# A change to a kernel

A Trainium2 kernel in raw Bass. Each change is traced through the code before it is run; then its result is given, and at the end why.

## The inputs

From the reference program:

~~~python
kernel_name = 'mk_flamingo_gated_d2_seqx_r8_5a30d8'
~~~

The reference program's inputs, by name, type and shape:

~~~text
x: float32 [4, 256, 256]
ctx_2048: float32 [4, 256, 256]
g_xattn: float32 [2]
g_ffn: float32 [2]
L0_xattn_Wq: float32 [256, 256]
L0_xattn_bq: float32 [256]
L0_xattn_Wkv: float32 [256, 512]
L0_xattn_bkv: float32 [512]
L0_xattn_Wp: float32 [256, 256]
L0_xattn_bp: float32 [256]
L0_ffn_router_weight: float32 [32, 256]
L0_ffn_e_bias: float32 [32]
L0_ffn_Wg: float32 [32, 176, 256]
L0_ffn_Wu: float32 [32, 176, 256]
L0_ffn_Wd: float32 [32, 256, 176]
L0_ffn_sWg: float32 [352, 256]
L0_ffn_sWu: float32 [352, 256]
L0_ffn_sWd: float32 [256, 352]
L1_ffn_gate_w: float32 [256, 32]
L1_ffn_wg: float32 [32, 256, 96]
L1_ffn_wu: float32 [32, 256, 96]
L1_ffn_wd: float32 [32, 96, 256]
L1_ffn_sg: float32 [256, 192]
L1_ffn_su: float32 [256, 192]
L1_ffn_sd: float32 [192, 256]
~~~

## The kernel

This version passes the check below. Parts that the changes do not touch are left out, as marked.

~~~python
from contextlib import ExitStack
import concourse.bass as bass
from concourse import mybir
F32 = mybir.dt.float32
F16 = mybir.dt.float16
BF16 = mybir.dt.bfloat16
I32 = mybir.dt.int32
U32 = mybir.dt.uint32
ALU = mybir.AluOpType
ACT = mybir.ActivationFunctionType
AX = mybir.AxisListType
P = 128
T = 1024
NT = T // P
# ... lines 15 to 41 left out
TOP = (8, 6)
BLOCKS = tuple((T * k + EXPERTS * (P - 1)) // P for k in TOP)
# ... lines 44 to 55 left out
def build(nc, a):
    ctx = ExitStack()
    with ctx:
# ... lines 59 to 91 left out
        stats = sb("stats", [P, NT, 6])
        mv = sb("mv", [P, NT, 2])
        rstd = sb("rstd", [P, NT])
# ... lines 95 to 138 left out
        before = sb("before", [P, P])
# ... lines 140 to 143 left out
        y_dram = [nc.dram_tensor(f"y_dram{i}", (T * TOP[i] + Y_RING * P, D), F32, kind="Internal").ap() for i in range(2)]
# ... lines 145 to 199 left out
        def norm_stats(dve, step, t, done, n=2):
            for i in range(t, t + n):
                last = dve.bn_stats(stats[:, i, :], x[:, i, :])
            step(last)
            for i in range(t, t + n):
                last = dve.bn_aggr(mv[:, i, :], stats[:, i, :])
            last.then_inc(done, 1)
        def norm_rstd(pool, step, t, turn, stats_ready, done, spread=1.0, n=2):
            at = slice(t, t + n)
            pool.wait_ge(stats_ready, turn + 1)
            pool.tensor_scalar(shift[:, at], mv[:, at, 0], -1.0, None, ALU.mult)
            step(pool.tensor_scalar(rstd[:, at], mv[:, at, 1], spread, spread * EPS, ALU.mult, ALU.add))
            step(pool.tensor_tensor(rstd[:, at], rstd[:, at], half[:, at], ALU.pow))
            pool.tensor_tensor(shift[:, at], shift[:, at], rstd[:, at], ALU.mult).then_inc(done, 1)
        def norm_apply(act, t, turn, rstd_ready, done, n=2):
            act.wait_ge(rstd_ready, turn + 1)
            for i in range(t, t + n):
                act.activation(xn[:, i, :], x[:, i, :], ACT.Identity, bias=shift[:, i:i + 1],
                               scale=rstd[:, i:i + 1]).then_inc(done, 1)
        c1 = {n: sem("c1_" + n) for n in (
            "dve", "pool", "ident", "stats", "rstd", "xn", "k_ps", "k_sb", "v_ps", "v_sb", "x_ps", "x_sb", "q_ps", "q_sb",
# ... lines 221 to 245 left out
        with nc.Block() as block:
# ... lines 247 to 267 left out
            def _(pool):
# ... lines 269 to 277 left out
                for u in range(NT // 2):
                    norm_rstd(pool, step, 2 * u, u, c1["stats"], c1["rstd"])
# ... lines 280 to 298 left out
                for layer in range(2):
                    k = TOP[layer]
# ... lines 301 to 306 left out
            def _(act):
# ... lines 308 to 315 left out
                norm_apply(act, 0, 0, c1["rstd"], c1["xn"])
                norm_apply(act, 2, 1, c1["rstd"], c1["xn"])
                act.wait_ge(ld["b"], 80)
                v_out(0)
                norm_apply(act, 4, 2, c1["rstd"], c1["xn"])
# ... lines 321 to 323 left out
                norm_apply(act, 6, 3, c1["rstd"], c1["xn"])
# ... lines 325 to 348 left out
            def _(dve):
                step = Chain(dve, c1["dve"])
                dve.wait_ge(ld["x"], 16)
                for u in range(NT // 2):
                    norm_stats(dve, step, 2 * u, c1["stats"])
# ... lines 354 to 492 left out
        SHARED = (3, 2)
        SUMMED_ON_PE = (1, 4, 7)
        GATE_SCALE = (2.5, 1.0)
        STEPS = HEADS0 * NT
# ... lines 497 to 501 left out
        for layer in range(2):
            for t in range(NT):
                units += [(layer, "shared", t, part) for part in range(SHARED[layer])]
            units += [(layer, "routed", b, 0) for b in range(BLOCKS[layer])]
        FIRST = (0, NT * SHARED[0] + BLOCKS[0])
        LAST = (FIRST[1], len(units))
        def routed(q):
            return units[q][1] == "routed"
# ... lines 510 to 512 left out
        def unit_of_block(n):
            layer = n >= BLOCKS[0]
            return FIRST[layer] + NT * SHARED[layer] + n - layer * BLOCKS[0]
        def ends(q):
            layer, kind, _, part = units[q]
            return kind == "routed" or part == SHARED[layer] - 1
# ... lines 519 to 526 left out
        def y_read(i):
            q = items[i]
            if routed(q):
                return cf["y_sb"], sum(1 for j in items[:i + 1] if routed(j))
            return cf["x_sh"], sum(1 for j in items[:i + 1] if not routed(j))
# ... lines 532 to 544 left out
        def scatters(layer, u):
            return [(k, t) for k in range(TOP[layer]) for t in (2 * u, 2 * u + 1)]
        c2 = {n: sem("c2_" + n) for n in ("max", "scores", "exp", "p16", "out_ps", "rden", "osb", "q_ps", "q")}
        pT_in = [sem(f"c2_pT_in{i}") for i in range(PT_RING)]
        cn = [{n: sem(f"cn{i}_" + n) for n in ("stats", "rstd", "xn")} for i in range(3)]
# ... lines 550 to 560 left out
        cf = {n: sem("cf_" + n) for n in (
            "xT_ps", "xT_sb", "g_ps", "s", "h", "hT_ps", "hT_sb", "down", "y_ps", "y_sb", "x_sh", "idx", "half", "pe_sum", "sum")}
        cx = {n: sem("cx_" + n) for n in (
            "scores", "bias", "exp", "rs", "pT_ps", "pT_a", "pT_d", "out_ps", "inv", "out", "x")}
# ... lines 565 to 577 left out
        with nc.Block() as block:
            @block.sync
            def _(sp):
                def turn(s):
                    sp.wait_ge(c2["p16"], s + 1)
                    if s >= PT_RING:
                        sp.wait_ge(c2["out_ps"], s - PT_RING + 1)
# ... lines 585 to 615 left out
                def blocks_in(layer):
                    sp.wait_ge(cp["tab"], layer + 1)
                    table = table_of(layer, 0)
                    sp.wait_ge(scattered[layer], 16 * NT * TOP[layer])
# ... lines 620 to 623 left out
                def sums_in(layer, t):
                    k = TOP[layer]
# ... lines 626 to 633 left out
                for s in range(STEPS):
                    turn(s)
                    if s in SHARED_AT:
                        sp.wait_ge(c2["q_ps"], SHARED_AFTER)
                        part = SHARED_AT.index(s)
                        sp.dma_start(sw[:, part, :], wffn[0][part]).then_inc(cw["shared"], 16)
                    if s in W_AT:
                        sp.wait_ge(c2["scores"], STEPS // 2)
                        tiles_in(0, 16 + W_AT.index(s), 1, gu0[0])
                sp.wait_ge(c2["scores"], STEPS)
                for first in (0, 4, 8, 12, 24, 28, 32, 36, 40):
                    if first == 32:
                        sp.wait_ge(c2["out_ps"], STEPS)
# ... lines 647 to 672 left out
            def _(pe):
                def scores(s):
                    t, head = step_at(s)
                    if t and head % 8 == 0:
                        pe.wait_ge(c2["q"], 2 * t - 1 + head // 8)
                    if s >= S_RING:
                        pe.wait_ge(c2["exp"], s - S_RING + 1)
# ... lines 680 to 682 left out
                    last.then_inc(c2["scores"], 1)
                def attend(s):
                    t, head = step_at(s)
                    if head == 0 and t >= 1:
                        pe.wait_ge(c2["osb"], t)
# ... lines 688 to 693 left out
                    last.then_inc(c2["out_ps"], 1)
                def q_transposed(j):
                    pe.wait_ge(c2["q"], j)
                    if j >= 10:
                        pe.wait_ge(cp["ranked"], j // 2 - 4)
                    q_tile_turned(pe, bank16(1, BF16), 1 + j // 2, j % 2 * 8, 8).then_inc(c2["q_ps"], 1)
                def o_transposed(u):
                    pe.wait_ge(c2["osb"], 2 * u + 2)
                    if u < 3:
                        pe.wait_ge(c2["q"], 10 + 2 * u)
                    if u == NT // 2 - 1:
                        pe.wait_ge(c2["exp"], STEPS)
                    elif u > 0:
                        pe.wait_ge(cp["ranked"], u)
                    ps = bank(post_bank(0, u))
                    for k in range(KD):
                        for i in range(2):
                            last = pe.transpose(ps[:, k * D + i * P:k * D + (i + 1) * P],
                                                osb[:, (2 * u + i) % TH, k * P:(k + 1) * P], ident[:, :])
                    last.then_inc(cp["o_ps"], 1)
# ... lines 714 to 721 left out
                def x_transposed(layer, u):
                    pe.wait_ge(cn[2 * layer]["xn"], 2 * u + 2)
# ... lines 724 to 756 left out
                def x_block_transposed(q):
                    layer, _, b, _ = units[q]
                    n = block_no(q)
                    slot = b % XS_RING
                    pe.wait_ge(xs_in[slot], 16 * ring_turn(layer, b, XS_RING))
                    if b == 0:
                        pe.wait_ge(cp["tab"], layer + 1)
                    if n >= 2:
                        pe.wait_ge(cf["xT_sb"], n - 1)
                    ps = bank((7, 0)[n % 2])
                    for k in range(KD):
                        last = pe.transpose(ps[:, k * P:(k + 1) * P], xs[:, slot, k * P:(k + 1) * P], ident[:, :])
                    last.then_inc(cf["xT_ps"], 1)
                def expert_in(q):
                    layer, _, b, _ = units[q]
                    if b == 0:
                        pe.wait_ge(cp["tab"], layer + 1)
                    _, of_block[q] = nc.values_load_multi_w_load_instructions(
                        tab[0:1, 1, b:b + 1], engines=(mybir.EngineType.PE,), min_val=0, max_val=EXPERTS - 1)
                def gate_up(q):
# ... lines 777 to 783 left out
                        pe.wait_ge(cp["x_sb"], turn_no(layer, index // 2))
                        for k in range(KD):
                            last = pe.matmul(out, xT[:, k, tile_cols(index)], sw[:, part, k * D:(k + 1) * D],
                                             start=k == 0, stop=k == KD - 1)
                    else:
                        n = block_no(q)
                        if index == 0 and layer == 0:
                            pe.wait_ge(gu0[0], 16 * (len(W_AT) + 5))
                            pe.wait_ge(gu0[1], 16 * 4)
                        elif index == 0:
                            pe.wait_ge(cw["gu1"], 16 * 6)
                            pe.wait_ge(cw["down1"], 16 * ROWS)
                        pe.wait_ge(cf["xT_sb"], n + 1)
                        for k in range(KD):
                            last = pe.matmul(out, xTs[:, n % 2, k, :],
                                             Wv[layer][:, k, :, :, bass.DynSlice(of_block[q][0], 1), :],
                                             start=k == 0, stop=k == KD - 1)
                    last.then_inc(cf["g_ps"], 1)
                def h_transposed(q):
                    pe.wait_ge(cf["h"], q + 1)
                    if q > 0:
                        pe.wait_ge(cf["hT_sb"], q)
                    _, rows, parts = unit_shape(q)
                    for c in range(parts):
                        last = pe.transpose(bank(4)[0:rows, c * P:(c + 1) * P], h[:, q % 2, c * rows:(c + 1) * rows], ident[:, :])
                    last.then_inc(cf["hT_ps"], 1)
                def down(q):
                    layer, kind, index, part = units[q]
                    i = item(q)
                    pe.wait_ge(cf["hT_sb"], q + 1)
                    if i >= 2 and part == 0:
                        pe.wait_ge(*y_read(i - 2))
                    _, rows, parts = unit_shape(q)
                    out = bank(5 + i % 2)[:, 0:D]
                    if kind == "routed" and layer == 0:
                        pe.wait_ge(dn_in[index % XS_RING], 32 * (index // XS_RING + 1))
                    for c in range(parts):
                        if kind == "shared":
                            w = sw[:, part, 2 * D:]
                        elif layer == 0:
                            w = dn[index % XS_RING][:, c, :]
                        else:
                            w = dn1[:, bass.DynSlice(of_block[q][0], 1), :].rearrange("p e n -> p (e n)")
                        last = pe.matmul(out, hT[0:rows, q % 2, c * P:(c + 1) * P], w, start=part == 0 and c == 0,
                                         stop=ends(q) and c == parts - 1)
                    last.then_inc(cf["down"], 1)
                def ffn(layer, i):
                    first, end = FIRST[layer], LAST[layer]
                    q = first + i
                    if q + 1 < end and routed(q + 1):
                        x_block_transposed(q + 1)
                    if q < end:
                        gate_up(q)
                    if q + 1 < end and routed(q + 1):
                        expert_in(q + 1)
                    if first <= q - 1 < end:
                        h_transposed(q - 1)
                    if first <= q - 2 < end:
                        down(q - 2)
                def scores1(n):
                    t = n // 2
                    pe.wait_ge(ld["ctok"], 16)
                    pe.wait_ge(cn[1]["xn"], t + 1)
                    if n >= 2:
                        pe.wait_ge(cx["exp"], n - 1)
                    for m in range(2):
                        for u in range(2):
                            at = (n % 2 * 2 + u) * HD1
                            rows = slice(at, at + HD1)
                            last = pe.matmul(bank(2 + 2 * (n % 2) + u)[:, m * D:(m + 1) * D], xn[rows, t, m * P:(m + 1) * P],
                                             ctok[rows, t, :], start=True, stop=True)
                    last.then_inc(cx["scores"], 1)
                def turn1(n, u):
                    if u == 0:
                        pe.wait_ge(cx["exp"], n + 1)
                        pe.wait_ge(cx["pT_d"], n)
                    else:
                        pe.wait_ge(cx["pT_a"], n)
                    for k in range(2):
                        for m in range(2):
                            last = pe.transpose(bank(6 + u)[:, k * D + m * P:k * D + (m + 1) * P],
                                                a1p[:, n % A1_RING, u, m, k * P:(k + 1) * P], ident[:, :])
                    last.then_inc(cx["pT_ps"], 1)
                def attend1(t):
                    pe.wait_ge(cx["pT_a"], 2 * t + 2)
                    pe.wait_ge(cx["pT_d"], 2 * t + 2)
                    if t >= 1:
                        pe.wait_ge(cx["out"], t)
                    for k in range(2):
                        for j in range(PER_TILE):
                            at = slice(j * HD1, (j + 1) * HD1)
                            last = pe.matmul(bank(0)[at, 0:D],
                                             ctxT[:, k, t * P + j * HD1:t * P + (j + 1) * HD1],
                                             a1pT[t % 2][:, j, k, :], start=k == 0, stop=k == 1, skip_group_check=True)
                    pe.wait_ge(cx["rs"], 2 * t + 2)
                    for m in range(2):
                        for j in range(PER_TILE):
                            at = j % 2 * 2 + m
                            inverse = a1rs[:, (2 * t + j // 2) % A1_RING, at:at + 1]
                            last = pe.matmul(bank(0)[j * HD1:(j + 1) * HD1, D + m * P:D + (m + 1) * P],
                                             inverse.to_broadcast([P, HD1]), ident[:, :], start=True, stop=True,
                                             skip_group_check=True)
                    last.then_inc(cx["out_ps"], 1)
                of_block = {}
                for s in range(S_RING):
                    scores(s)
                for s in range(STEPS + LAG):
                    if s + S_RING < STEPS:
                        scores(s + S_RING)
                    w, at = divmod(s, 2 * HEADS0)
                    if 1 <= w <= 3:
                        if at == 5:
                            o_transposed(w - 1)
                        elif at == 7:
                            project(w - 1)
                        elif at == 11:
                            x_transposed(0, w - 1)
                        elif at == 13:
                            route(0, w - 1)
                        elif at == 23:
                            rank(0, w - 1)
                    if s in TURN_AT:
# ... lines 906 to 922 stand in the diff
                    u, at = divmod(i - 8, 4)
                    if i < 2 * NT:
                        scores1(i)
                    if 2 <= i < 2 * NT + 2:
                        turn1(i - 2, 0)
                        turn1(i - 2, 1)
                    if 4 <= i < 2 * NT + 4 and i % 2 == 0:
                        attend1((i - 4) // 2)
                    if at == 0 and 0 <= u < NT // 2:
                        x_transposed(1, u)
                    elif at == 1 and 0 <= u < NT // 2:
                        route(1, u)
                    elif at == 2 and 0 <= u < NT // 2:
                        rank(1, u)
                for i in range(LAST[1] - FIRST[1] + 2):
                    if i == 4:
                        spread(1)
                    ffn(1, i)
                for n, t in enumerate(SUMMED_ON_PE):
                    pe.wait_ge(*y2_landed(1, t))
                    for k in range(TOP[1]):
                        last = pe.matmul(bank(2 + n)[:, 0:D], ident[:, :], rows_of(1, t)[:, k * D:(k + 1) * D], start=k == 0,
                                         stop=k == TOP[1] - 1)
                    last.then_inc(cf["pe_sum"], 1)
            @block.scalar
            def _(act):
                def exp(s):
                    t, head = step_at(s)
                    act.wait_ge(c2["max"], s + 1)
                    if s >= 2:
                        act.wait_ge(c2["p16"], s - 1)
                    act.activation(e[:, s % 2, :], bank(s_bank(s), 2), ACT.Exp, bias=nmax[:, s % S_RING:s % S_RING + 1],
                                   accum_out=esum[:, t, head:head + 1]).then_inc(c2["exp"], 1)
                def o_out(u):
                    act.wait_ge(cp["o_ps"], u + 1)
                    for k in range(KD):
                        last = act.activation(oT[:, k, pair_cols(u)], bank(post_bank(0, u))[:, k * D:(k + 1) * D],
                                              ACT.Copy, scale=out_scale[:, k:k + 1])
                    last.then_inc(cp["o_sb"], 1)
                def x_out(layer, u):
                    act.wait_ge(cp["x_ps"], turn_no(layer, u))
                    act.activation(xT[:, :, pair_cols(u)], bank(post_bank(layer, u)).rearrange("p (k n) -> p k n", k=KD),
                                   ACT.Copy).then_inc(cp["x_sb"], 1)
                def route_out(layer, u):
                    act.wait_ge(cp["route_ps"], turn_no(layer, u))
                    act.wait_ge(cp["placed"], turn_no(layer, u) - 1)
                    act.activation(score[:, :, :], bank(post_bank(layer, u))[:, 0:2 * EXPERTS].rearrange("p (t e) -> p t e", t=2),
                                   ACT.Tanh, scale=0.5).then_inc(cp["route_sb"], 1)
                def x_block_out(q):
                    n = block_no(q)
                    act.wait_ge(cf["xT_ps"], n + 1)
                    if n >= 2:
                        act.wait_ge(cf["g_ps"], unit_of_block(n - 2) + 1)
                    act.activation(xTs[:, n % 2, :, :], bank((7, 0)[n % 2])[:, 0:D].rearrange("p (k n) -> p k n", k=KD),
                                   ACT.Copy).then_inc(cf["xT_sb"], 1)
                def silu(q):
                    act.wait_ge(cf["g_ps"], q + 1)
                    if q >= 2:
                        act.wait_ge(cf["h"], q - 1)
                    n_units, _, _ = unit_shape(q)
                    act.activation(sg[:, q % 2, 0:n_units], bank(2 + q % 2)[:, 0:n_units], ACT.Silu).then_inc(cf["s"], 1)
                def y_block_out(q):
                    layer, _, b, _ = units[q]
                    act.wait_ge(cf["down"], q + 1)
                    act.wait_ge(cf["idx"], block_no(q) + 1)
                    earlier = ring_turn(layer, b, Y_RING) - 1
                    if earlier:
                        act.wait_ge(y_out[b % Y_RING], 16 * earlier)
                    act.activation(ybuf[:, b % Y_RING, :], bank(5 + item(q) % 2)[:, 0:D], ACT.Copy,
                                   scale=dot[:, b % XS_RING, 1:2]).then_inc(cf["y_sb"], 1)
                def ffn(layer, i):
                    first, end = FIRST[layer], LAST[layer]
                    q = first + i
                    if q + 1 < end and routed(q + 1):
                        x_block_out(q + 1)
                    if q < end:
                        silu(q)
                    if first <= q - 2 < end and routed(q - 2):
                        y_block_out(q - 2)
                def exp1(n):
                    act.wait_ge(cx["bias"], n + 1)
                    if n >= A1_RING:
                        act.wait_ge(cx["pT_ps"], 2 * (n - A1_RING) + 2)
                        act.wait_ge(cx["rs"], n - A1_RING + 1)
                    for u in range(2):
                        for m in range(2):
                            at = 2 * u + m
                            last = act.activation(a1p[:, n % A1_RING, u, m, :], bank(2 + 2 * (n % 2) + u)[:, m * D:(m + 1) * D],
                                                  ACT.Exp, bias=a1nb[:, n % A1_RING, at:at + 1],
                                                  accum_out=a1sum[:, n % A1_RING, at:at + 1])
                    last.then_inc(cx["exp"], 1)
                def inverse_out1(t):
                    act.wait_ge(cx["out_ps"], t + 1)
                    act.activation(inv1[:, :], bank(0)[:, D:2 * D], ACT.Copy, scale=tgate[:, 1:2]).then_inc(cx["inv"], 1)
                def turned1(n):
                    t = n // 2
                    act.wait_ge(cx["pT_ps"], 2 * n + 2)
                    if t >= 2:
                        act.wait_ge(cx["out_ps"], t - 1)
                    act.activation(a1pT[t % 2][:, n % 2 * 2 + 1, :, :], bank(7).rearrange("p (k m) -> p k m", k=2),
                                   ACT.Copy).then_inc(cx["pT_a"], 1)
                for s in range(STEPS):
                    exp(s)
                    w, at = divmod(s, 2 * HEADS0)
                    if 1 <= w <= 3:
                        if at == 7:
                            o_out(w - 1)
                        elif at == 11:
                            norm_apply(act, 2 * w - 2, w - 1, cn[0]["rstd"], cn[0]["xn"])
                        elif at == 13:
# ... lines 1033 to 1045 stand in the diff
                norm_apply(act, 1, 1, cn[1]["rstd"], cn[1]["xn"], 1)
                for i in range(2 * NT + 6):
                    u, at = divmod(i - 8, 4)
                    if at == 0 and 0 <= u < NT // 2:
                        norm_apply(act, 2 * u, u, cn[2]["rstd"], cn[2]["xn"])
                    elif at == 1 and 0 <= u < NT // 2:
                        x_out(1, u)
                    if i < 2 * NT and i % 4 == 3 and i // 4 < 3:
                        norm_apply(act, 2 * (i // 4) + 2, i // 4 + 2, cn[1]["rstd"], cn[1]["xn"])
                    if 5 <= i < 2 * NT + 5 and i % 2 == 1:
                        inverse_out1((i - 5) // 2)
                    if i < 2 * NT:
                        exp1(i)
                    if at == 1 and 0 <= u < NT // 2:
                        route_out(1, u)
                    if 2 <= i < 2 * NT + 2:
                        turned1(i - 2)
                for i in range(LAST[1] - FIRST[1] + 2):
                    ffn(1, i)
            @block.vector
            def _(dve):
                step = Chain(dve, chain["dve"])
                def row_max(s):
                    dve.wait_ge(c2["scores"], s + 1)
                    if s >= S_RING:
                        dve.wait_ge(c2["exp"], s - S_RING + 1)
                    dve.tensor_reduce(nmax[:, s % S_RING:s % S_RING + 1], bank(s_bank(s), 2), AX.X,
                                      ALU.max, negate=True).then_inc(c2["max"], 1)
                def inverse_sum(t):
                    dve.wait_ge(c2["exp"], (t + 1) * HEADS0)
                    dve.reciprocal(rden[:, t, :], esum[:, t, :]).then_inc(c2["rden"], 1)
                def heads(v):
                    return v.rearrange("p (h d) -> p h d", h=HEADS0)
                def tile_out(t):
                    dve.wait_ge(c2["out_ps"], (t + 1) * HEADS0)
                    dve.wait_ge(c2["rden"], t + 1)
                    dve.tensor_tensor(heads(osb[:, t % TH, :]), heads(bank(0)[:, 0:D]),
                                      rden[:, t, :].unsqueeze(2).to_broadcast([P, HEADS0, HD0]), ALU.mult).then_inc(c2["osb"], 1)
                def post_x(u):
                    two = slice(2 * u, 2 * u + 2)
                    dve.wait_ge(cp["y_ps"], u + 1)
                    dve.scalar_tensor_tensor(x[:, two, :], bank(post_bank(0, u)).rearrange("p (t n) -> p t n", t=2), tgate[:, 0:1],
                                             x[:, two, :], ALU.mult, ALU.add).then_inc(cp["x"], 1)
                    dve.wait_ge(cp["x"], u + 1)
                    norm_stats(dve, step, 2 * u, cn[0]["stats"])
                def over_tokens(v, n):
                    return v.unsqueeze(1).to_broadcast([P, n, EXPERTS])
# ... lines 1093 to 1100 left out
                def choose0(part, u):
# ... lines 1102 to 1108 left out
                    elif part == 1:
# ... lines 1110 to 1114 left out
                    elif part == 2:
                        step(dve.tensor_reduce(gpad[:, :, 0:GROUPS], pairs[:, :, :, :], AX.X, ALU.max))
                        pick_first(gpad, top8, 2)
                    elif part == 3:
                        pick_marked(gpad, top8, gout, 2)
                        step(dve.tensor_tensor(gmask[:, :, :], gout[:, :, 0:GROUPS], gpad[:, :, 0:GROUPS], ALU.not_equal))
                    elif part == 4:
# ... lines 1122 to 1126 left out
                    elif part == 5:
# ... lines 1128 to 1138 left out
                def place(part, layer, u):
                    k = TOP[layer]
# ... lines 1141 to 1151 left out
                    elif part == 1:
# ... lines 1153 to 1158 left out
                    elif part == 2:
# ... lines 1160 to 1209 left out
                def hidden(q):
# ... lines 1211 to 1217 left out
                    if routed(q):
# ... lines 1219 to 1229 left out
                def goes_to(layer, b, part):
# ... lines 1231 to 1236 left out
                    elif part == 1:
# ... lines 1238 to 1256 left out
                def ffn(layer, i):
                    first, end = FIRST[layer], LAST[layer]
                    q = first + i
                    if first <= q - 1 < end:
                        hidden_turned(q - 1)
                    if q < end:
                        hidden(q)
                    if first <= q - 2 < end and not routed(q - 2) and ends(q - 2):
                        shared_out(q - 2)
                    if q < end and routed(q):
                        b = units[q][2]
                        if b == 0:
                            for part in range(3):
                                goes_to(layer, 0, part)
                        if b % IDX and b - b % IDX + IDX < BLOCKS[layer]:
                            goes_to(layer, b - b % IDX + IDX, b % IDX - 1)
                def pooled(layer, t):
                    return t >= 2 if layer == 0 else t in SUMMED_ON_PE
                def routed_sum(layer, t):
                    n = TOP[layer] // 2 * D
# ... lines 1277 to 1290 left out
                    elif not pooled(layer, t):
# ... lines 1292 to 1294 left out
                def sums_normed(t, n):
                    dve.wait_ge(cf["sum"], t + n)
                    norm_stats(dve, step, t, cn[1]["stats"], n)
                def row_max1(n):
                    dve.wait_ge(cx["scores"], n + 1)
                    if n >= A1_RING:
                        dve.wait_ge(cx["exp"], n - A1_RING + 1)
                    dve.tensor_reduce(a1nb[:, n % A1_RING, :], bank(2 + 2 * (n % 2), 2).rearrange("p (m n) -> p m n", n=D), AX.X,
                                      ALU.max, negate=True).then_inc(cx["bias"], 1)
                def inverse_sum1(n):
                    dve.wait_ge(cx["exp"], n + 1)
                    if n >= A1_RING:
                        dve.wait_ge(cx["out_ps"], (n - A1_RING) // 2 + 1)
                    dve.reciprocal(a1rs[:, n % A1_RING, :], a1sum[:, n % A1_RING, :]).then_inc(cx["rs"], 1)
                def turned1(n):
                    t = n // 2
                    dve.wait_ge(cx["pT_ps"], 2 * n + 1)
                    if t >= 2:
                        dve.wait_ge(cx["out_ps"], t - 1)
                    dve.tensor_copy(a1pT[t % 2][:, n % 2 * 2, :, :], bank(6).rearrange("p (k m) -> p k m", k=2)).then_inc(cx["pT_d"], 1)
                def tile_out1(t):
                    dve.wait_ge(cx["inv"], t + 1)
                    dve.tensor_tensor(out1[:, :], bank(0)[:, 0:D], inv1[:, :], ALU.mult).then_inc(cx["out"], 1)
                    dve.wait_ge(cx["out"], t + 1)
                    dve.tensor_tensor(x[:, t, :], x[:, t, :], out1[:, :], ALU.add).then_inc(cx["x"], 1)
                    if t % 2 == 1:
                        dve.wait_ge(cx["x"], t + 1)
                        norm_stats(dve, step, t - 1, cn[2]["stats"])
                def q_out(j):
                    dve.wait_ge(c2["q_ps"], j + 1)
                    dve.tensor_copy(q_turned(1 + j // 2, j % 2 * 8, 8),
                                    bank16(1, BF16).rearrange("p (h n) -> p h n", h=8)).then_inc(c2["q"], 1)
                for s in range(STEPS):
                    row_max(s)
                    if s - 3 in TURN_AT:
                        q_out(TURN_AT.index(s - 3))
                    t, at = divmod(s, HEADS0)
                    if t and at == 2:
                        inverse_sum(t - 1)
                    elif t and at == 6:
                        tile_out(t - 1)
                    w, at = divmod(s, 2 * HEADS0)
                    if 1 <= w <= 3:
                        if at == 11:
                            post_x(w - 1)
                        elif 17 <= at < 23:
                            choose0(at - 17, w - 1)
                        elif 23 <= at < 25:
                            place(at - 23, 0, w - 1)
# ... lines 1344 to 1364 stand in the diff
                    routed_sum(0, t)
                    sums_normed(t, 1)
                for i in range(2 * NT + 8):
                    u, at = divmod(i - 10, 4)
                    if at == 0 and 0 <= u < NT // 2:
                        choose1(u)
                    elif at == 1 and 0 <= u < NT // 2:
                        place(2, 1, u)
                        place(3, 1, u)
                    if i < 2 * NT:
                        row_max1(i)
                    if 1 <= i <= 2 * NT:
                        inverse_sum1(i - 1)
                    if 5 <= i < 2 * NT + 5 and i % 2 == 1:
                        tile_out1((i - 5) // 2)
                    if 2 <= i < 2 * NT + 2:
                        turned1(i - 2)
                    if i < 12 and i % 4 < 2:
                        routed_sum(0, i // 4 * 2 + 2 + i % 4)
                        if i % 4 == 1:
                            sums_normed(i // 4 * 2 + 2, 2)
                    if at == 0 and 0 <= u < NT // 2:
                        place(0, 1, u)
                        place(1, 1, u)
                for i in range(LAST[1] - FIRST[1] + 2):
                    if i == 1:
                        tables(0, 1)
                    elif i == 5:
                        tables(1, 1)
                    ffn(1, i)
                for t in range(NT):
                    routed_sum(1, t)
            @block.gpsimd
            def _(pool):
                step = Chain(pool, chain["pool"])
                def quantize(s):
                    pool.wait_ge(c2["exp"], s + 1)
                    if s >= P_RING:
                        pool.wait_ge(*pT_landed(s - P_RING))
                    pool.tensor_scalar(p16[:, s % P_RING, :], e[:, s % 2, :], PMAX, LIFT, ALU.mult,
                                       ALU.add).then_inc(c2["p16"], 1)
                def scatter(layer, i):
                    per = 2 * TOP[layer]
                    u = i // per
                    k, t = scatters(layer, u)[i % per]
                    if i == 0:
                        pool.wait_ge(padded[layer], 16)
                    if i % per == 0:
                        pool.wait_ge(cp["placed"], turn_no(layer, u))
                        pool.wait_ge(cn[2 * layer]["xn"], 2 * u + 2)
                    pool.indirect_dma_start(
                        xs_dram[layer][:, :], bass.IndirectOffsetOnAxis(posi[:, t, k:k + 1], 0), xaug[:, t, :],
                        None).then_inc(scattered[layer], 16)
                def y_scatter(layer, b):
                    n = layer * BLOCKS[0] + b
                    pool.wait_ge(cf["y_sb"], n + 1)
                    pool.wait_ge(cf["idx"], n + 1)
                    slot = b % XS_RING
                    pool.indirect_dma_start(
                        y_dram[layer][:, :], bass.IndirectOffsetOnAxis(idxi[:, slot:slot + 1], 0), ybuf[:, b % Y_RING, :],
                        None).then_inc(y_out[b % Y_RING], 16)
                def half_sum(layer, t):
                    n = TOP[layer] // 2 * D
                    y = rows_of(layer, t)
                    pool.wait_ge(*y2_landed(layer, t))
                    step(pool.tensor_tensor(y[:, 0:n], y[:, 0:n], y[:, n:2 * n], ALU.add))
                    n //= 2
                    pool.tensor_tensor(y[:, 0:n], y[:, 0:n], y[:, n:2 * n], ALU.add).then_inc(cf["half"], 1)
                sent = 0
                for s in range(STEPS):
                    quantize(s)
                    w, at = divmod(s, 2 * HEADS0)
                    if 1 <= w <= 3 and at == 9:
                        norm_rstd(pool, step, 2 * w - 2, w - 1, cn[0]["stats"], cn[0]["rstd"])
# ... lines 1439 to 1451 stand in the diff
                    norm_rstd(pool, step, t, turn, cn[1]["stats"], cn[1]["rstd"], 1.0 / SCALE1 ** 2, n)
                def rstd2(u):
                    norm_rstd(pool, step, 2 * u, u, cn[2]["stats"], cn[2]["rstd"])
                rstd1(0, 1, 0)
                rstd1(1, 1, 1)
                for t in range(2, 5):
                    half_sum(0, t)
                rstd1(2, 2, 2)
                for t in range(5, NT):
                    half_sum(0, t)
                rstd1(4, 2, 3)
                rstd2(0)
# ... lines 1464 to 1469 stand in the diff
                    elif i == 17:
                        rstd2(3)
                for b in range(BLOCKS[1]):
                    y_scatter(1, b)
def _columns(w):
    import numpy as np
    n = w.shape[1] // P
    return np.ascontiguousarray(w.reshape(KD, P, n, P).transpose(2, 1, 0, 3))
def _expert_tiles(gate, up, down, s_gate, s_up, s_down):
    import numpy as np
    e_, d, i = gate.shape
    j = i // ROWS
    def cols(w):
        return w.reshape(e_, d, j, ROWS).transpose(1, 2, 0, 3).reshape(d, j * P)
    rows = down.reshape(e_, j, ROWS, d).transpose(1, 0, 2, 3).reshape(j * P, d)
    pad = -s_gate.shape[1] % P
    g = np.concatenate([s_gate, np.zeros((d, pad), gate.dtype), cols(gate)], 1)
    u = np.concatenate([s_up, np.zeros((d, pad), gate.dtype), cols(up)], 1)
    r = np.concatenate([s_down, np.zeros((pad, d), gate.dtype), rows], 0)
    n = g.shape[1] // P
    g, u = _columns(g), _columns(u)
    gu = np.stack([g, u], 3).reshape(n, P, 4 * P)
    return np.ascontiguousarray(np.concatenate([gu, r.reshape(n, P, d)], 2))
def _arrays(inp):
    import numpy as np
    i = {k: np.asarray(v) for k, v in inp.items()}
    x = i["x"].reshape(T, D)
    c = i["ctx_2048"].reshape(T, D)
    return {
        "x": np.ascontiguousarray(x), "ctx": np.ascontiguousarray(c), "ctxT": np.ascontiguousarray(c.T),
        "g_xattn": i["g_xattn"], "g_ffn": i["g_ffn"],
        "Wq": i["L0_xattn_Wq"], "bq": i["L0_xattn_bq"], "Wkv": i["L0_xattn_Wkv"], "bk": i["L0_xattn_bkv"][:D],
        "bv": np.ascontiguousarray(i["L0_xattn_bkv"][D:].reshape(KD, P).T),
        "Wp": i["L0_xattn_Wp"], "bp": i["L0_xattn_bp"], "e_bias": i["L0_ffn_e_bias"],
        "rw": np.ascontiguousarray(np.stack([i["L0_ffn_router_weight"].T, i["L1_ffn_gate_w"]])),
        "wffn0": _expert_tiles(i["L0_ffn_Wg"].transpose(0, 2, 1), i["L0_ffn_Wu"].transpose(0, 2, 1),
                               i["L0_ffn_Wd"].transpose(0, 2, 1), i["L0_ffn_sWg"].T, i["L0_ffn_sWu"].T,
                               i["L0_ffn_sWd"].T),
        "wffn1": _expert_tiles(i["L1_ffn_wg"], i["L1_ffn_wu"], i["L1_ffn_wd"], i["L1_ffn_sg"], i["L1_ffn_su"],
                               i["L1_ffn_sd"]),
    }
def kernel(**inputs):
    import numpy as np
    import concourse.bacc as bacc
    from concourse.bass_utils import run_bass_kernel_spmd
    nc = bacc.Bacc("TRN2", target_bir_lowering=False, num_devices=1)
# ... lines 1516 to 1522 left out
~~~

## The check

Each version is built for the chip and then run in the instruction-level simulator with its race detector on. The run must end, and the outputs must be finite and agree with the reference within bounds. A version can fail by a data race, a semaphore race, a deadlock, NaN or inf, wrong values, a read of memory that it has not written, or a refusal by the build. The simulator fills memory that was never written with NaN and refuses most reads of bytes that still belong to an earlier tile.

## Change 1, to the kernel above

~~~diff
--- before.py
+++ after.py
@@ -906,17 +906,22 @@
                         q_transposed(TURN_AT.index(s))
                     if s >= LAG:
                         attend(s - LAG)
-                o_transposed(3)
-                for i in range(LAST[0] - FIRST[0] + 2):
-                    if i == 1:
+                    if s == STEPS:
+                        pe.wait_ge(c2["exp"], STEPS)
+                    if s in (STEPS, STEPS + 1):
+                        ffn(0, s - STEPS)
+                for i in range(2, LAST[0] - FIRST[0] + 2):
+                    if i == 3:
+                        o_transposed(3)
+                    elif i == 4:
                         project(3)
-                    elif i == 4:
+                    elif i == 7:
                         x_transposed(0, 3)
-                    elif i == 5:
+                    elif i == 8:
                         route(0, 3)
-                    elif i == 6:
+                    elif i == 9:
                         rank(0, 3)
-                    elif i == 9:
+                    elif i == 12:
                         spread(0)
                     ffn(0, i)
                 for i in range(2 * NT + 7):
@@ -1033,13 +1038,14 @@
                             x_out(0, w - 1)
                         elif at == 15:
                             route_out(0, w - 1)
-                o_out(3)
                 for i in range(LAST[0] - FIRST[0] + 2):
                     if i == 3:
+                        o_out(3)
+                    elif i == 6:
                         norm_apply(act, 6, 3, cn[0]["rstd"], cn[0]["xn"])
-                    elif i == 4:
+                    elif i == 7:
                         x_out(0, 3)
-                    elif i == 5:
+                    elif i == 8:
                         route_out(0, 3)
                     ffn(0, i)
                 norm_apply(act, 0, 0, cn[1]["rstd"], cn[1]["xn"], 1)
@@ -1344,21 +1350,22 @@
                         elif 27 <= at < 29:
                             place(at - 25, 0, w - 1)
                 inverse_sum(NT - 1)
-                tile_out(NT - 1)
                 for i in range(LAST[0] - FIRST[0] + 2):
-                    if i == 1:
+                    if i == 2:
+                        tile_out(NT - 1)
+                    elif i == 4:
                         post_x(3)
-                    elif i == 5:
+                    elif i == 8:
                         for part in range(6):
                             choose0(part, 3)
                         place(0, 0, 3)
                         place(1, 0, 3)
-                    elif i == 6:
+                    elif i == 9:
                         place(2, 0, 3)
                         place(3, 0, 3)
-                    elif i == 7:
+                    elif i == 10:
                         tables(0, 0)
-                    elif i == 10:
+                    elif i == 13:
                         tables(1, 0)
                     ffn(0, i)
                 for t in range(2):
@@ -1439,13 +1446,14 @@
                     if s >= 61 and s % 2 == 1:
                         scatter(0, sent)
                         sent += 1
-                while sent < 42:
-                    scatter(0, sent)
-                    sent += 1
-                norm_rstd(pool, step, 6, 3, cn[0]["stats"], cn[0]["rstd"])
-                while sent < NT * TOP[0]:
-                    scatter(0, sent)
-                    sent += 1
+                for j in range(sent, NT * TOP[0]):
+                    if j == 40:
+                        norm_rstd(pool, step, 6, 3, cn[0]["stats"], cn[0]["rstd"])
+                    if j < 48:
+                        pool.wait_ge(cf["s"], j - sent + 1)
+                    elif j < 56:
+                        pool.wait_ge(cf["s"], j - 48 + 16)
+                    scatter(0, j)
                 for b in range(BLOCKS[0]):
                     y_scatter(0, b)
                 def rstd1(t, n, turn):
@@ -1464,6 +1472,8 @@
                 rstd1(6, 2, 4)
                 rstd2(1)
                 for i in range(NT * TOP[1]):
+                    if 30 <= i < 46:
+                        pool.wait_ge(cf["s"], FIRST[1] + i - 29)
                     scatter(1, i)
                     if i == 10:
                         rstd2(2)
~~~

### Trace

1. The diff in order.
 - PE: `ffn(0, 0)` and `ffn(0, 1)` move inside the attention loop at s = STEPS and STEPS+1, behind a wait on `c2["exp"]`. `o_transposed(3)` goes to i=3, `project` to 4, `x_transposed` to 7, `route` to 8, `rank` to 9, `spread` to 12. Banks 2 to 6, bank 0 and `post_bank(0, 3)`.
 - ACT: `o_out(3)` to i=3, `norm_apply` to 6, `x_out` to 7, `route_out` to 8.
 - DVE: `tile_out(7)` to i=2, `post_x(3)` to 4, `choose0` and `place` to 8 and 9, `tables` to 10 and 13.
 - Pool, layer 0: scatters from `sent` to 63 gain waits on `cf["s"]`; `norm_rstd` moves to j=40.
 - Pool, layer 1: scatters 30 to 45 wait for `cf["s"] >= FIRST[1] + i - 29`.

2. Does PE reach s = STEPS+1? The loop is `range(STEPS + LAG)`, so LAG must be at least 2. LAG's line is left out, but the passing loop bounds it. `attend(16t)` waits `osb >= t`, and `tile_out(t-1)` follows `row_max(16t+6)`, whose scores PE issues at iteration 16t+6-S_RING. That must come no later than 16t+LAG, so S_RING+LAG >= 6. Score slots take two banks each beside banks 0 and 1, so S_RING is at most 3 and LAG at least 3. Both trips run.

3. Can the new `pe.wait_ge(c2["exp"], STEPS)` lock? STEPS is 128. Every `scores` call was issued by s = 127. `exp(127)` needs `p16 >= 126`, that is `quantize(125)`, which needs an earlier pT transfer and through `turn` an `out_ps` count of 126-P_RING-PT_RING. PE has issued `attend(128-LAG)`, giving 129-LAG. In the loop, `exp(s)` had to finish with only s-LAG attends issued, which requires LAG <= P_RING+PT_RING+1; then 129-LAG is sufficient. This closes.

4. PSUM at the early units: `gate_up(0)` and `gate_up(1)` write banks 2 and 3, `h_transposed(0)` bank 4. Their last readers are `row_max` and `exp`; `exp(s)` waits for `max`, and PE waits for all 128 exps. The remaining attends write bank 0 only. Whether `sg` or `h` shares bytes with attention buffers is in lines left out.

5. The tail of layer 0's attention. DVE does `hidden(0)` at i=0, `hidden_turned(0)` and `hidden(1)` at i=1, then waits for `out_ps >= 128` in `tile_out(7)`. PE's `ffn(0, 1)` needs `h >= 1`, which is already supplied, so the attends follow. PE i=2 needs `h >= 2` and `hT_sb >= 1`, both from DVE i<=1. PE i=3 needs `osb >= 8` from DVE i=2. ACT i=3 reads o_ps; PE i=4 projects; DVE i=4 runs `post_x(3)`. No cycle here.

6. Pool, layer 0. `sent` counts odd s from 61 to 127: 34. j=34 waits s>=1, and j=39 waits s>=6, meaning `silu(5)` at ACT i=5. At j=40 `norm_rstd` precedes the wait for 7, so ACT's `norm_apply` at i=6 gets its rstd before `silu(6)`. j=47 waits for 14. j=48 starts pair 3 (16 scatters per pair), waits for 16, then `placed >= 4`, produced at DVE i=9. j=55 waits for 55-48+16 = 23, met by `silu(22)` at i=22. Layer 0 has 8*3 = 24 shared units, so the first routed unit is 24 and `x_block_transposed(24)` comes at i=23, after `gate_up(22)`. Scatters 56 to 63 have no such wait, so the chain clears by one trip.

7. The later route steps keep their relative order: `x_transposed` and `x_out` at 7, `route`, `route_out` and `choose0` at 8, `rank` and `place(2)` at 9. Tile 6 is first needed by `gate_up(18)`. `x_block_transposed` uses bank 7 only from i=23. Those dependencies close in program order on each engine.

8. Pool, layer 1: does the same one-trip margin exist? There are 8*6 = 48 scatters. i=30 waits for FIRST[1]+1, i=38 for FIRST[1]+9, and the last, i=45, for FIRST[1]+16. `silu(q)` ends with `.then_inc(cf["s"], 1)` once per unit, so FIRST[1]+16 is reached only when `silu(FIRST[1]+15)` completes.

9. Who produces that? Layer 1 has 8*2 = 16 shared units, FIRST[1] to FIRST[1]+15; FIRST[1]+16 is routed block 0. `silu(FIRST[1]+15)` waits for `g_ps >= FIRST[1]+16`, from `gate_up(FIRST[1]+15)` at PE i=15. At that trip PE first runs `if q + 1 < end and routed(q + 1): x_block_transposed(q + 1)`, which waits for `xs_in[0]` at block 0's turn. ACT at i=15 likewise calls `x_block_out(q + 1)` before `silu(q)`.

10. What fills `xs_in[0]`? `blocks_in(1)` has `sp.wait_ge(scattered[layer], 16 * NT * TOP[layer])`, which is 768: all 48 scatters. Pool has issued 45 (0 to 44) when it stops at i=45, so the count can reach at most 720. The load lines themselves are left out, but they stand behind this wait, and the load must carry layer 1's scattered rows.

11. Could another increment release it? The printed increment of `cf["s"]` is in `silu` alone, and its consumers count it as q+1. ACT cannot run `silu(FIRST[1]+15)` ahead of `x_block_out`, since its stream is in order. PE cannot issue the matmul behind its own unmet wait. The loop is Pool i=45 -> silu 15 -> gate_up 15 -> block 0 transpose -> block load -> scatters 45 to 47 -> Pool.

12. Weighing: the layer 0 rearrangement closes on the printed lines, with possible aliasing unseen. The layer 1 wait exceeds what PE can supply by one unit, and the cycle exists on every schedule. The version is forecast to stop with Pool, SP, PE and ACT waiting on each other.

Verdict before the run: it deadlocks (chance of passing: 3 in 100).

### Result

The version deadlocked.

~~~text
DeadlockException: Deadlock detected!
simulate(): machine quiescent with 5 timeline(s) still parked — deadlock:
  Core 0: PE waits for SP, SP waits for PL, PL waits for ACT, ACT waits for PE.
  Core 0: PE is stuck at I-13565 (EventSemaphore, just before kernel.py:768): xs_in0 (Sem186) is 192 and must be >= 208. SP I-4856 (DMACopy, kernel.py:607) would add 16, but comes 2 instructions after I-4851, where SP is stuck; 9 more instructions would add to it.
  Core 0: SP is stuck at I-4851 (EventSemaphore, just before kernel.py:607): scattered1 (Sem180) is 720 and must be >= 768. PL I-24235 (DMACopy, kernel.py:1422) would add 16, but comes 1 instruction after I-24234, where PL is stuck; 2 more instructions would add to it.
  Core 0: PL is stuck at I-24234 (RegisterMove, just before kernel.py:1422): cf_s (Sem217) is 134 and must be >= 135. ACT I-18783 (Activation, kernel.py:988) would add 1, but comes 3 instructions after I-18779, where ACT is stuck; 79 more instructions would add to it.
  Core 0: ACT is stuck at I-18779 (EventSemaphore, just before kernel.py:981): cf_xT_ps (Sem214) is 95 and must be >= 96. PE I-13567 (Matmult, kernel.py:768) would add 1, but comes 2 instructions after I-13565, where PE is stuck; 78 more instructions would add to it.
  Core 0: DVE is stuck at I-21980 (EventSemaphore, just before kernel.py:1235): cf_hT_ps (Sem219) is 133 and must be >= 134. PE I-13586 (Matmult, kernel.py:808) would add 1, but comes 10 instructions after I-13565, where PE is stuck; 80 more instructions would add to it.
~~~

## Trying a fix

Steps 8 to 11 found this fault. Pool's line asks `cf_s` >= 135, which is `FIRST[1] + 16` at i=45. PE's line asks `xs_in0` >= 208, SP's `scattered1` >= 768 at 720 after 45 scatters, and ACT's `cf_xT_ps` >= 96.

~~~diff
--- before.py
+++ after.py
@@ -1473,5 +1473,5 @@
                 rstd2(1)
                 for i in range(NT * TOP[1]):
-                    if 30 <= i < 46:
+                    if 30 <= i < 45:
                         pool.wait_ge(cf["s"], FIRST[1] + i - 29)
                     scatter(1, i)
~~~

The last gated scatter, i=44, now waits for `FIRST[1] + 15`, supplied by `silu(FIRST[1] + 14)` at trip 14, before block 0 is touched at trip 15. Scatters 45 to 47 then follow ungated and bring `scattered[1]` to 768. The layer 0 gates end at 23, one trip early too, and that phase has already run. What remains is a late race or aliasing in layer 1's routed units that the deadlock hid; their order is unchanged, so this weighs little. Chance of passing: 92 in 100.

The patched version passed the check.

The passing run confirms that ending the gates at scatter 44 breaks the cycle, and that no late race or aliasing shows in the simulator; the patched version was not run on a chip. The patch cures the fault. It gives up the pacing of one scatter, number 45. Lowering the count to `FIRST[1] + i - 30` would also fit the printed lines and keep all 16 waits, though the one at scatter 30 would already be met by layer 0's last unit; no run tested it.

## Why change 1 failed

The deciding rule comes from the code: each engine's stream takes its waits in program order, so a wait whose supply stands behind work that the waiting engine has still to issue can never be met. Before the change, layer 1's scatters had no wait on `cf["s"]`, so Pool reached the last scatter whatever layer 1's feed-forward units did. A chip would hang too (not run).

The trace in hindsight. The forecast was right, by the real cause. Steps 8 to 11 decided it, and their values match the message. Step 1 is false in "scatters from `sent` to 63 gain waits on `cf["s"]`": the branches `j < 48` and `j < 56` give waits to 34 to 55 only, as step 6 later has it. Step 10 rested on left-out load lines; the message confirms that SP's DMACopy behind the `scattered1` wait feeds `xs_in0`. Step 4's doubt about `sg` or `h` sharing bytes is not settled by the deadlock, but the patched version, which leaves those buffers alone, passed in the simulator. Layer 0's chain in steps 5 to 7 got through, since the stop came in layer 1.

To carry over. When a producer's work is throttled on a consumer's progress counter, take each throttled trip, the last one included, and check that the unit it waits for can finish without that trip's work or anything that the producer issues after it, counting prefetches of the next unit that the consuming engines issue ahead of it.
